# A change to a kernel

A Trainium2 kernel in raw Bass for eight cores. Each change is traced through the code before it is run; then its result is given, and at the end why.

## The inputs

From the reference program:

~~~python
kernel_name = 'mk_prb_d1_jaxref_1024_92bada'
def setup_inputs(seed: int = 0):
    np.random.seed(seed)
    _w = jnp.asarray
    def _L0_attn_setup():
        import jax, jax.numpy as jnp
        import numpy as np
        import math
        NEG_INF = -1e+38
        def wkv_scan(w, u, k, v):
            B, T, C = k.shape
            def step(carry, kv_t):
                a, b, pp = carry
                kt, vt = kv_t
                ww = u + kt
                q = jnp.maximum(pp, ww)
                e1 = jnp.exp(pp - q)
                e2 = jnp.exp(ww - q)
                y = (e1 * a + e2 * vt) / (e1 * b + e2)
                ww2 = pp + w
                q2 = jnp.maximum(ww2, kt)
                e1b = jnp.exp(ww2 - q2)
                e2b = jnp.exp(kt - q2)
                return ((e1b * a + e2b * vt, e1b * b + e2b, q2), y)
            init = (jnp.zeros((B, C), k.dtype), jnp.zeros((B, C), k.dtype), jnp.full((B, C), NEG_INF, k.dtype))
            kT = jnp.swapaxes(k, 0, 1)
            vT = jnp.swapaxes(v, 0, 1)
            _, ys = jax.lax.scan(step, init, (kT, vT))
            return jnp.swapaxes(ys, 0, 1)
        key = jax.random.key(seed)
        B, T, C = (16, 1024, 1024)
        k1, k2, k3, k4 = jax.random.split(key, 4)
        x = jax.random.normal(k1, (B, T, C), dtype=jnp.float32)
        scale = 0.02
        Wk = jax.random.normal(k2, (C, C), dtype=jnp.float32) * scale
        Wr = jax.random.normal(k3, (C, C), dtype=jnp.float32) * scale
        Wo = jax.random.normal(k4, (C, C), dtype=jnp.float32) * scale
        h = np.arange(C, dtype=np.float64)
        decay_speed = -5.0 + 8.0 * (h / (C - 1)) ** (0.7 + 1.3 * 1)
        zigzag = ((np.arange(C) + 1) % 3 - 1) * 0.5
        time_first = np.ones(C) * math.log(0.3) + zigzag
        return {'x': x, 'Wk': Wk, 'Wr': Wr, 'Wo': Wo, 'time_decay': jnp.asarray(decay_speed, dtype=jnp.float32), 'time_first': jnp.asarray(time_first, dtype=jnp.float32)}
    _L0_attn_in = _L0_attn_setup()
    def _L0_ffn_setup():
        import jax, jax.numpy as jnp
        import numpy as np
        DIM = 1024
        HIDDEN = 3072
        SCALE = 1.0 / 127.0
        def _dequant(w_int, dtype):
            return w_int.astype(dtype) * jnp.asarray(SCALE, dtype)
        key = jax.random.key(seed)
        k_x, k_g, k_u, k_d = jax.random.split(key, 4)
        x = jax.random.normal(k_x, (4, 2048, DIM), dtype=jnp.float32)
        w_gate = jax.random.randint(k_g, (HIDDEN, DIM), -127, 128, dtype=jnp.int32)
        w_up = jax.random.randint(k_u, (HIDDEN, DIM), -127, 128, dtype=jnp.int32)
        w_down = jax.random.randint(k_d, (DIM, HIDDEN), -127, 128, dtype=jnp.int32)
        return {'x': x, 'w_gate': w_gate, 'w_up': w_up, 'w_down': w_down}
    _L0_ffn_in = _L0_ffn_setup()
    _d = {
        "L0_attn_x": _L0_attn_in["x"],
        "L0_attn_Wk": _L0_attn_in["Wk"],
        "L0_attn_Wr": _L0_attn_in["Wr"],
        "L0_attn_Wo": _L0_attn_in["Wo"],
        "L0_attn_time_decay": _L0_attn_in["time_decay"],
        "L0_attn_time_first": _L0_attn_in["time_first"],
        "L0_ffn_w_gate": _L0_ffn_in["w_gate"],
        "L0_ffn_w_up": _L0_ffn_in["w_up"],
        "L0_ffn_w_down": _L0_ffn_in["w_down"],
    }
    _x0 = _d["L0_attn_x"]
    _d["L0_attn_x"] = jax.random.normal(jax.random.fold_in(jax.random.key(seed), 1), (8, 4096, 1024), dtype=_x0.dtype)
    del _x0
    return _d
~~~

## The kernel

This version passes the check below. Parts that the changes do not touch are left out, as marked.

~~~python
import numpy as np
import concourse.bass as bass
import concourse.mybir as mybir
from concourse.bass_utils import run_bass_kernel_spmd
from contextlib import ExitStack
F32 = mybir.dt.float32
BF16 = mybir.dt.bfloat16
F16 = mybir.dt.float16
I32 = mybir.dt.int32
Act = mybir.ActivationFunctionType
Alu = mybir.AluOpType
AX = mybir.AxisListType.X
NCORE = 8
T = 4096
C = 1024
HID = 3072
D = 128
TC = 512
NCH = T // TC
G = C // D
HG = HID // D
NT = TC // D
R = 4
NX = 4
# ... lines 25 to 45 stand in the diff
RING_END = []
for kind0, i0 in SLOTS:
# ... lines 48 to 62 stand in the diff
    gu_hbm = nc.dram_tensor("w_gu", [HG, D, 2048], I32, kind="ExternalInput").ap()
    kr_hbm = nc.dram_tensor("w_kr", [G, D, 2048], F32, kind="ExternalInput").ap()
    wd_hbm = nc.dram_tensor("w_dn", [D, 2, HG * 512], I32, kind="ExternalInput").ap()
    wo_hbm = nc.dram_tensor("w_o", [D, 2, G * 512], F32, kind="ExternalInput").ap()
# ... lines 67 to 81 stand in the diff
        names += [f"wd{i}" for i in range(8)] + ["wo0", "wo1", "xd0", "xd1"]
        for name in names:
            sem[name] = es.enter_context(nc.semaphore(name))
        def sb(name, shape, dt):
            return es.enter_context(nc.sbuf_tensor(name, shape, dt)).ap()
        tdt = sb("tdt", [D, G], F32)
        tft = sb("tft", [D, G], F32)
        etd = sb("etd", [D, G], F32)
        wv = sb("wv", [D, G], F32)
        ewv = sb("ewv", [D, G], F32)
        euv = sb("euv", [D, G], F32)
        eps_t = sb("eps_t", [D, 1], F32)
        nm = [sb(f"nm{i}", [D, G], F32) for i in range(2)]
        esb = sb("esb", [D, G], F32)
        kmax = sb("kmax", [D, G], F32)
        stt = sb("stt", [D, G, 2], F32)
        bnst = [sb(f"bnst{i}", [D, 12], F32) for i in range(2)]
        mv = [sb(f"mv{i}", [D, 2], F32) for i in range(2)]
        lnv = [sb(f"lnv{i}", [D, 1], F32) for i in range(2)]
        rstd = [sb(f"rstd{i}", [D, 1], F32) for i in range(2)]
        nbias = [sb(f"nbias{i}", [D, 1], F32) for i in range(2)]
        ones_t = sb("ones_t", [D, D], F16)
        ident = sb("ident", [D, D], F16)
        wd_bf = sb("wd_bf", [D, 2, HG * 512], BF16)
        wo_bf = sb("wo_bf", [D, 2, G * 512], BF16)
        ring = [sb(f"ring{i}", [D, 2048], BF16) for i in range(R)]
# ... lines 108 to 128 stand in the diff
            if NX <= l < 2 * NX:
                return sem[f"xa{l - NX}"], 16
            return sem[f"xl{l % NX}"], 16 * max(1, l // NX)
        def loaded(n):
            if n < NS:
# ... lines 134 to 140 stand in the diff
            c, j = i // 8, i % 8
            t0 = c * TC + (j % NT) * D
            return t0, (j // NT) * 512
        with nc.Block() as blk:
# ... lines 145 to 152 stand in the diff
                    t0, c0 = out_rows(i)
                    if i >= NXR:
                        sy.wait_ge(sem[f"st{i % NXR}"], 16 * (i // NXR))
                    sy.dma_start(out=xres[i % NXR],
                                 in_=x_hbm[t0:t0 + D, c0:c0 + 512]).then_inc(sem[f"xr{i % NXR}"], 16)
                def out_store(i):
                    t0, c0 = out_rows(i)
                    sy.wait_ge(sem["v_add"], i + 1)
                    sy.dma_start(out=out_hbm[t0:t0 + D, c0:c0 + 512],
                                 in_=xres[i % NXR]).then_inc(sem[f"st{i % NXR}"], 16)
                    if i + 3 < 8 * NCH:
                        res_load(i + 3)
                for l in range(2 * NX):
                    x_load(l)
                sy.dma_start(out=tdt, in_=td_hbm).then_inc(sem["io_td"], 16)
# ... lines 168 to 211 stand in the diff
            def _(gp):
                def wd_block(hg):
                    gp.dma_start(out=wd_bf[:, 0, hg * 512:(hg + 1) * 512],
                                 in_=wd_hbm[:, 0, hg * 512:(hg + 1) * 512]).then_inc(sem[f"wd{hg // 6}"], 16)
                def wo_block(k):
                    gp.dma_start(out=wo_bf[:, 0, k * 1024:(k + 1) * 1024],
                                 in_=wo_hbm[:, 0, k * 1024:(k + 1) * 1024]).then_inc(sem["wo0"], 16)
                def wd_second(k):
                    gp.dma_start(out=wd_bf[:, 1, k * 3072:(k + 1) * 3072],
                                 in_=wd_hbm[:, 1, k * 3072:(k + 1) * 3072]).then_inc(sem[f"wd{4 + k}"], 16)
                def wo_second():
                    gp.dma_start(out=wo_bf[:, 1, :], in_=wo_hbm[:, 1, :]).then_inc(sem["wo1"], 16)
                gp.wait_ge(sem["v_c"], 1)
                gp.affine_select(out=ident, in_=ones_t, pattern=[[1, D]], base=0, channel_multiplier=-1,
                                 compare_op=Alu.is_equal, fill=0.0).then_inc(sem["g_id"], 1)
                gp.wait_ge(sem["xl3"], 16)
                for n in range(NS):
                    if n >= R:
                        gp.wait_ge(*unit_done(n - R))
# ... lines 231 to 237 stand in the diff
                        wo_block(n - NS + 4)
                gp.wait_ge(sem["s_xt"], 2 * NX)
# ... lines 240 to 248 stand in the diff
                    pk, pi = SLOTS[q - 3]
                    if pk == "gu":
                        te.wait_ge(sem["v_h"], pi + 1)
                    elif pk == "kr":
                        te.wait_ge(sem["v_zA"], pi + 1)
                    else:
                        te.wait_ge(sem["s_ev"], pi + 1)
                        te.wait_ge(sem["v_ev"], pi + 1)
                def tr(l):
                    acquire("tr", l)
                    te.wait_ge(sem["s_xt"], l + 1)
                    for cb in range(G):
                        ins = te.matmul(bank("tr", l, cb // 4)[:, (cb % 4) * D:(cb % 4 + 1) * D],
                                        xt[l % 2][:, cb * D:(cb + 1) * D], ident, start=True, stop=True)
                    ins.then_inc(sem["t_tr"], 1)
                def xn_ready(c):
                    if c < 2:
# ... lines 266 to 277 stand in the diff
                                        start=(gc == 0), stop=(gc == G - 1))
                    ins.then_inc(sem[done_a], 1)
                    for gc in range(G):
# ... lines 281 to 296 stand in the diff
                        te.wait_ge(sem[f"wo{half}"], 16 if half else 64)
                    if j == 0:
                        te.wait_ge(sem["v_op"], G * (c + 1) if c else 2 * G - 1)
                    for g in range(G):
                        ins = te.matmul(ps_o[i % 2], outp[c % 2][:, g * TC + tt * D:g * TC + (tt + 1) * D],
                                        wo_bf[:, half, g * 512:(g + 1) * 512], start=False, stop=(g == G - 1))
                    ins.then_inc(sem["t_out"], 1)
                te.wait_ge(sem["g_id"], 1)
                for l in range(NT):
                    tr(l)
                xn_ready(0)
                proj("gu", 0, 0, "t_g", "t_u")
                tr(4)
                proj("gu", 1, 0, "t_g", "t_u")
                tr(5)
                proj("gu", 2, 0, "t_g", "t_u")
                tr(6)
                tr(7)
                proj("kr", 0, 0, "t_k", "t_r")
                xn_ready(1)
                for s in range(1, 2 * G):
                    for i in range(3 * s, 3 * s + 3):
# ... lines 319 to 327 stand in the diff
                        if 1 <= c < NCH - 1:
                            proj("kr", G * (c + 1) + g, c + 1, "t_k", "t_r")
                        out_unit(8 * c + g)
            @blk.scalar
            def _(sc):
                def ln_rstd(l):
                    sc.wait_ge(sem["v_bn"], l + 1)
                    sc.activation(out=lnv[l % 2], in_=mv[l % 2][:, 1:2], func=Act.Ln, bias=eps_t)
                    sc.drain()
# ... lines 337 to 342 stand in the diff
                        sc.wait_ge(sem["t_tr"], l - 1)
                    sc.wait_ge(sem["v_nb"], l + 1)
                    sc.activation(out=xt[l % 2], in_=x_tile(l), func=Act.Identity,
                                  bias=nbias[l % 2], scale=rstd[l % 2]).then_inc(sem["s_xt"], 1)
                def ln_flip(l):
# ... lines 348 to 356 stand in the diff
                    c, t = l // NT, l % NT
                    sc.wait_ge(sem["t_tr"], l + 1)
                    sc.copy(out=xn[c % 2][:, 0:4, t * D:(t + 1) * D],
                            in_=bank("tr", l, 0).rearrange("p (k t) -> p k t", t=D)).then_inc(sem["s_ev"], 1)
                def att_rec(a):
                    sc.wait_ge(sem["v_den"], a + 1)
                    sc.activation(out=den, in_=den, func=Act.Ln)
                    sc.drain()
# ... lines 365 to 370 stand in the diff
                    sc.activation(out=ek, in_=bank("kr", a, 0), func=Act.Exp, bias=nm[c % 2][:, g:g + 1])
                    sc.wait_ge(sem["t_r"], a + 1)
                    sc.activation(out=enr, in_=bank("kr", a, 1), func=Act.Exp,
                                  scale=-1.0).then_inc(sem["s_ek"], 1)
                def gate(i):
                    if i >= 3:
                        sc.wait_ge(sem["v_h"], i - 2)
# ... lines 378 to 383 stand in the diff
                ln_xt(0)
                ln_rstd(2)
                ln_xt(1)
                ln_ev(0)
                ln_rstd(3)
# ... lines 389 to 399 left out
                sc.wait_ge(sem["io_td"], 16)
                sc.activation(out=etd, in_=tdt, func=Act.Exp).then_inc(sem["s_etd"], 1)
                sc.wait_ge(sem["v_w"], 1)
                sc.activation(out=ewv, in_=wv, func=Act.Exp)
                sc.wait_ge(sem["io_tf"], 16)
                sc.activation(out=euv, in_=tft, func=Act.Exp).then_inc(sem["s_ew"], 1)
                gate(0)
                ln_ev(4)
                ln_xt(6)
                gate(1)
                ln_ev(5)
                ln_xt(7)
                gate(2)
                ln_ev(6)
                ln_ev(7)
                att_exp(0)
                for s in range(1, 2 * G):
                    for i in range(3 * s, 3 * s + 3):
                        gate(i)
                    att_rec(s - 1)
# ... lines 420 to 442 stand in the diff
                    ve.wait_ge(*x_landed(l))
                    for k in range(2):
                        ve.bn_stats(out=bnst[l % 2][:, 6 * k:6 * k + 6],
                                    in_=x_tile(l)[:, 512 * k:512 * (k + 1)])
                    ve.drain()
                    ve.bn_aggr(out=mv[l % 2], in_=bnst[l % 2]).then_inc(sem["v_bn"], 1)
                def ln_nb(l):
                    ve.wait_ge(sem["s_rstd"], l + 1)
                    if l >= 2:
                        ve.wait_ge(sem["s_xt"], l - 1)
                    ve.scalar_tensor_tensor(out=nbias[l % 2], in0=mv[l % 2][:, 0:1], scalar=-1.0,
                                            in1=rstd[l % 2], op0=Alu.mult, op1=Alu.mult).then_inc(sem["v_nb"], 1)
                def ln_ev(l):
                    c, t = l // NT, l % NT
                    ve.wait_ge(sem["t_tr"], l + 1)
                    ve.tensor_copy(xn[c % 2][:, 4:8, t * D:(t + 1) * D],
                                   bank("tr", l, 1).rearrange("p (k t) -> p k t", t=D)).then_inc(sem["v_ev"], 1)
                def att_max(a):
                    c, g = KR[a]
                    ve.wait_ge(sem["t_k"], a + 1)
                    ve.reduce_max(kmax[:, g:g + 1], bank("kr", a, 0), axis=AX)
                    ve.drain()
                    ve.scalar_tensor_tensor(out=nm[c % 2][:, g:g + 1], in0=kmax[:, g:g + 1], scalar=-1.0,
                                            in1=nm[(c + 1) % 2][:, g:g + 1],
                                            op0=Alu.mult, op1=Alu.min).then_inc(sem["v_nm"], 1)
                def att_scan(a):
                    g = KR[a][1]
                    ve.wait_ge(sem["s_es"], a + 1)
                    ve.drain()
                    ve.tensor_scalar_mul(SAB[:, :, 0], stt[:, g, :], esb[:, g:g + 1])
                    ve.wait_ge(sem["s_ek"], a + 1)
                    ve.tensor_mul(zA, ek, bank("kr", a, 1)).then_inc(sem["v_zA"], 1)
# ... lines 475 to 479 left out
                def att_den(a):
                    g = KR[a][1]
                    ve.drain()
                    ve.scalar_tensor_tensor(out=den, in0=ek, scalar=euv[:, g:g + 1], in1=SAB[:, 1, 0:TC],
                                            op0=Alu.mult, op1=Alu.add)
                    ve.scalar_tensor_tensor(out=zA, in0=zA, scalar=euv[:, g:g + 1], in1=SAB[:, 0, 0:TC],
                                            op0=Alu.mult, op1=Alu.add)
                    ve.tensor_copy(stt[:, g, :], SAB[:, :, TC])
                    ve.drain()
                    ve.scalar_tensor_tensor(out=den, in0=enr, scalar=1.0, in1=den,
                                            op0=Alu.add, op1=Alu.mult).then_inc(sem["v_den"], 1)
                def att_out(a):
                    c, g = KR[a]
                    ve.wait_ge(sem["s_rec"], a + 1)
                    ve.tensor_mul(outp[c % 2][:, g * TC:(g + 1) * TC], zA, den).then_inc(sem["v_op"], 1)
                def ffn_h(i):
                    c, hg = GU[i]
                    ve.wait_ge(sem["s_sil"], i + 1)
                    ve.wait_ge(sem["t_u"], i + 1)
# ... lines 499 to 504 stand in the diff
                    ve.tensor_add(xres[i % NXR], xres[i % NXR], ps_o[i % 2]).then_inc(sem["v_add"], 1)
                ve.memset(ones_t, 1.0)
                ve.memset(eps_t, EPS)
                ve.memset(nm[1], NM_INIT)
# ... lines 509 to 536 left out
                ffn_h(2)
# ... lines 538 to 540 left out
                for s in range(1, 2 * G):
                    att_scan(s - 1)
                    ffn_h(3 * s)
                    att_den(s - 1)
                    ffn_h(3 * s + 1)
                    ffn_h(3 * s + 2)
                    att_max(s)
                    att_out(s - 1)
                att_scan(2 * G - 1)
# ... lines 550 to 565 stand in the diff
                        if g >= 1:
# ... lines 567 to 578 stand in the diff
           L0_ffn_w_gate, L0_ffn_w_up, L0_ffn_w_down):
    x = np.asarray(L0_attn_x, dtype=np.float32)
    def cols(w, n):
        return np.asarray(w).reshape(n, D, G, D).transpose(0, 3, 2, 1)
# ... lines 583 to 586 left out
    w_gu = np.ascontiguousarray(np.stack([cols(L0_ffn_w_gate, HG), cols(L0_ffn_w_up, HG)], axis=2)
                                .reshape(HG, D, 2048).astype(np.int32))
    w_dn = np.ascontiguousarray(rows(L0_ffn_w_down, HG).astype(np.int32))
# ... lines 590 to 603 left out
~~~

## The check

Each version is built for the chip and then run in the instruction-level simulator with its race detector on. The run must end, and the outputs must be finite and agree with the reference within bounds. A version can fail by a data race, a semaphore race, a deadlock, NaN or inf, wrong values, a read of memory that it has not written, or a refusal by the build. The simulator fills memory that was never written with NaN and refuses most reads of bytes that still belong to an earlier tile.

## Change 1, to the kernel above

~~~diff
--- before.py
+++ after.py
@@ -25,21 +25,18 @@
 NXR = 4
 NM_INIT = 1.0e30
 EPS = 1e-5
+QP = HG // 2
+NPR = NCH // 2 - 1
+PPQ = 14
+CPQ = 6
 GU = [(0, 0), (0, 1), (0, 2), (1, 0), (1, 1), (1, 2)]
 for g0 in range(1, G):
     GU += [(0, 3 * g0), (1, 3 * g0), (0, 3 * g0 + 1), (1, 3 * g0 + 1), (0, 3 * g0 + 2), (1, 3 * g0 + 2)]
-GU += [(c0, h0) for c0 in range(2, NCH) for h0 in range(HG)]
 KR = [(s0 % 2, s0 // 2) for s0 in range(2 * G)] + [(c0, g0) for c0 in range(2, NCH) for g0 in range(G)]
 SLOTS = [("tr", l0) for l0 in range(NT)]
 SLOTS += [("gu", 0), ("tr", 4), ("gu", 1), ("tr", 5), ("gu", 2), ("tr", 6), ("tr", 7), ("kr", 0)]
 for s0 in range(1, 2 * G):
     SLOTS += [("gu", 3 * s0), ("gu", 3 * s0 + 1), ("gu", 3 * s0 + 2), ("kr", s0)]
-for c0 in range(NCH):
-    if c0 >= 2:
-        SLOTS += [("gu", HG * c0 + h0) for h0 in range(HG)]
-    for g0 in range(G):
-        if 1 <= c0 < NCH - 1:
-            SLOTS.append(("kr", G * (c0 + 1) + g0))
 SLOT_AT = {u: q for q, u in enumerate(SLOTS)}
 RING = []
 RING_AT = {}
@@ -48,15 +45,24 @@
     if kind0 == "tr":
         continue
     c0, row0 = GU[i0] if kind0 == "gu" else KR[i0]
-    use0 = 0 if c0 < 2 else c0 - 1
-    if (kind0, row0, use0) not in RING:
-        RING.append((kind0, row0, use0))
+    if (kind0, row0, 0) not in RING:
+        RING.append((kind0, row0, 0))
         RING_END.append(0)
-    n0 = RING.index((kind0, row0, use0))
+    n0 = RING.index((kind0, row0, 0))
     RING_AT[(kind0, i0)] = n0
     RING_END[n0] = i0 + 1
+NS = len(RING)
+for c0 in range(2, NCH):
+    for g0 in range(G):
+        RING_AT[("kr", G * c0 + g0)] = len(RING)
+        RING.append(("kr", g0, c0))
+        RING_END.append(G * c0 + g0 + 1)
+    if c0 % 2 == 0:
+        for h0 in range(HG):
+            RING_AT[("q", QP * (c0 // 2 - 1) + h0 // 2, h0 % 2)] = len(RING)
+            RING.append(("q", h0, c0))
+            RING_END.append(PPQ * (QP * (c0 // 2 - 1) + h0 // 2 + 1))
 NU = len(RING)
-NS = HG + G
 def build_nc():
     nc = bass.Bass("TRN2", target_bir_lowering=False)
     x_hbm = nc.dram_tensor("x_tm", [T, C], F32, kind="ExternalInput").ap()
@@ -67,15 +73,15 @@
     td_hbm = nc.dram_tensor("td_in", [D, G], F32, kind="ExternalInput").ap()
     tf_hbm = nc.dram_tensor("tf_in", [D, G], F32, kind="ExternalInput").ap()
     out_hbm = nc.dram_tensor("out_tm", [T, C], F32, kind="ExternalOutput").ap()
-    gu_bfd = nc.dram_tensor("gu_bfd", [HG, D, 2048], BF16, kind="Internal").ap()
+    gu_bfd = nc.dram_tensor("gu_bfd", [HG, D, 2048], F16, kind="Internal").ap()
     kr_bfd = nc.dram_tensor("kr_bfd", [G, D, 2048], BF16, kind="Internal").ap()
     es = ExitStack()
     with es:
         sem = {}
         names = ["io_td", "io_tf", "s_etd", "v_w", "s_ew", "g_id", "v_c",
-                 "t_tr", "t_g", "t_u", "t_k", "t_r", "t_out",
-                 "s_sil", "s_rstd", "s_xt", "s_ev", "s_es", "s_ek", "s_rec",
-                 "v_bn", "v_nb", "v_ev", "v_nm", "v_h", "v_zA", "v_den", "v_op", "v_add"]
+                 "t_tr", "t_g", "t_u", "t_k", "t_r", "t_out", "t_p", "g_t", "g_s",
+                 "s_sil", "s_rstd", "s_xt", "s_ev", "s_es", "s_ek", "s_rec", "s_cp", "s_sq",
+                 "v_bn", "v_nb", "v_ev", "v_nm", "v_h", "v_zA", "v_den", "v_op", "v_add", "v_cc", "v_hq"]
         names += [f"ldc{i}" for i in range(R)] + [f"ldb{i}" for i in range(R)] + [f"wb{i}" for i in range(R)]
         names += [f"xl{i}" for i in range(NX)] + [f"xa{i}" for i in range(NX)]
         names += [f"xr{i}" for i in range(NXR)] + [f"st{i}" for i in range(NXR)]
@@ -108,21 +114,37 @@
         h_act = [sb(f"h_act{i}", [D, HG * TC], BF16) for i in range(2)]
         outp = [sb(f"outp{i}", [D, G * TC], BF16) for i in range(2)]
         xn = [sb(f"xn{i}", [D, G, TC], F16) for i in range(2)]
-        x_buf = [sb(f"x_buf{i}", [D, C], F32) for i in range(NX)]
-        xt = [sb(f"xt{i}", [D, C], F16) for i in range(2)]
+        x_all = sb("x_all", [D, NX * C], F32)
+        work = sb("work", [D, 5640], F32)
         xres = [sb(f"xres{i}", [D, 512], F32) for i in range(NXR)]
-        silu = [sb(f"silu{i}", [D, TC], F32) for i in range(3)]
-        ek = sb("ek", [D, TC], F32)
-        enr = sb("enr", [D, TC], F32)
-        zA = sb("zA", [D, TC], F32)
-        den = sb("den", [D, TC], F32)
-        SAB = sb("SAB", [D, 2, TC + 4], F32)
+        x_buf = [x_all[:, i * C:(i + 1) * C] for i in range(NX)]
+        x_sum = x_all.bitcast(F16).rearrange("p (k b t) -> p k b t", k=4, b=G // 2)
+        ek, enr, zA, den = [work[:, 512 * i:512 * (i + 1)] for i in range(4)]
+        SAB = work[:, 2048:2048 + 2 * (TC + 4)].rearrange("p (a t) -> p a t", a=2)
+        silu = [work[:, 3080 + 512 * i:3080 + 512 * (i + 1)] for i in range(3)]
+        xt = [work[:, 4616 + 512 * i:4616 + 512 * (i + 1)].bitcast(F16) for i in range(2)]
+        c1b = [work[:, 512 * i:512 * (i + 1)] for i in range(2)]
+        u2b = [work[:, 1024 + 512 * i:1024 + 512 * (i + 1)] for i in range(2)]
+        u3b = [work[:, 2048 + 512 * i:2048 + 512 * (i + 1)] for i in range(2)]
+        sil21 = work[:, 3072:3584]
+        w_sum = [work[:, 3584 + 512 * i:4096 + 512 * i].bitcast(F16).rearrange("p (m j) -> p m j", m=2)
+                 for i in range(4)]
         pair = [[es.enter_context(nc.psum_tensor(f"ps{i}_{m}", [D, 512], F32)).ap() for m in range(2)]
                 for i in range(3)]
         ps_o = [es.enter_context(nc.psum_tensor(f"ps_o{i}", [D, 512], F32)).ap() for i in range(2)]
         x_first = wd_bf[:, 1, 0:2 * NX * C].bitcast(F32)
         def bank(kind, idx, m):
+            if kind == "kr" and idx >= 2 * G:
+                return pair[2 - idx % 2][m]
             return pair[SLOT_AT[(kind, idx)] % 3][m]
+        def bank_x(qd, m):
+            return pair[2 - qd % 2][m]
+        bank_v = pair[0]
+        bank_w = ps_o
+        def row_w(n):
+            return ring[n % R] if RING[n][0] == "kr" else ring[n % R].bitcast(F16)
+        def row_parts(n):
+            return row_w(n).rearrange("p (m k j) -> p m k j", m=2, k=2)
         def x_tile(l):
             return x_first[:, (l - NX) * C:(l - NX + 1) * C] if NX <= l < 2 * NX else x_buf[l % NX]
         def x_landed(l):
@@ -134,7 +156,10 @@
                 return sem[f"ldc{n % R}"], 16 * (n // R + 1)
             return sem[f"ldb{n % R}"], 16 * ((n - NS) // R + 1)
         def unit_done(n):
-            return sem["t_u" if RING[n][0] == "gu" else "t_r"], RING_END[n]
+            return sem[{"gu": "t_u", "kr": "t_r", "q": "t_p"}[RING[n][0]]], RING_END[n]
+        def flips_landed(eng, c):
+            for i in range(2):
+                eng.wait_ge(sem[f"xd{i}"], 32 * (c - 1))
         def wb_done(n):
             return sem[f"wb{n % R}"], 16 * (n // R + 1)
         def out_rows(i):
@@ -145,8 +170,11 @@
             @blk.sync
             def _(sy):
                 def x_load(l):
+                    c = l // NT
                     if l >= 2 * NX:
                         sy.wait_ge(sem["s_xt"], l - NX + 1 if l >= 3 * NX else l - 2 * NX + 1)
+                    if c >= 4 and c % 2 == 0 and l % NT == 0:
+                        sy.wait_ge(sem["t_p"], PPQ * QP * (c // 2 - 1))
                     sy.dma_start(out=x_tile(l),
                                  in_=x_hbm[l * D:(l + 1) * D, :]).then_inc(x_landed(l)[0], 16)
                 def res_load(i):
@@ -168,44 +196,46 @@
                 sy.dma_start(out=tft, in_=tf_hbm).then_inc(sem["io_tf"], 16)
                 for i in range(3):
                     res_load(i)
-                for n in range(NU + R):
-                    if n < NU:
-                        kind, row, use = RING[n]
-                        scr = gu_bfd if kind == "gu" else kr_bfd
-                        if use == 0:
-                            sy.wait_ge(*loaded(n))
-                            sy.dma_start(out=scr[row], in_=ring[n % R]).then_inc(sem[f"wb{n % R}"], 16)
-                            if 12 <= n < 12 + 2 * NX and n % 2 == 0:
-                                x_load(2 * NX + n // 2 - 6)
-                        else:
-                            sy.wait_ge(*unit_done(n - R))
-                            if n - R < NS:
-                                sy.wait_ge(*wb_done(n - R))
-                            if use == 1:
-                                sy.wait_ge(*wb_done(RING.index((kind, row, 0))))
-                            sy.dma_start(out=ring[n % R], in_=scr[row]).then_inc(sem[f"ldb{n % R}"], 16)
-                    m = n - R
-                    if m == NS - 1:
-                        for i in range(7):
-                            out_store(i)
-                    if m < NS:
-                        continue
-                    kind, row, use = RING[m]
-                    c = use + 1
-                    if kind == "kr":
-                        if row >= 1 or c == 2:
-                            out_store(8 * (c - 1) + row - 1)
-                        if c == 2 and row == 0:
-                            x_load(NT * (c + 1))
-                        if c + 1 < NCH and row in (0, 2, 4):
-                            x_load(NT * (c + 1) + row // 2 + 1)
-                    else:
-                        if row == 1:
-                            out_store(8 * (c - 1) + 7)
-                        if row == 20 and c + 2 < NCH:
-                            x_load(NT * (c + 2))
-                for i in range(8 * (NCH - 1), 8 * NCH):
-                    out_store(i)
+                def row_load(n):
+                    kind, row, c = RING[n]
+                    sy.wait_ge(*unit_done(n - R))
+                    sy.dma_start(out=row_w(n), in_=(kr_bfd if kind == "kr" else gu_bfd)[row]
+                                 ).then_inc(sem[f"ldb{n % R}"], 16)
+                for n in range(NS):
+                    kind, row, c = RING[n]
+                    sy.wait_ge(*loaded(n))
+                    sy.dma_start(out=(gu_bfd if kind == "gu" else kr_bfd)[row],
+                                 in_=row_w(n)).then_inc(sem[f"wb{n % R}"], 16)
+                    if 12 <= n < 12 + 2 * NX and n % 2 == 0:
+                        x_load(2 * NX + n // 2 - 6)
+                for i in range(R):
+                    sy.wait_ge(sem[f"wb{i}"], 16 * (NS // R))
+                n = NS
+                while n < NS + R:
+                    row_load(n)
+                    n += 1
+                for c in range(NCH):
+                    if c >= 2 and c % 2 == 0:
+                        out_store(8 * c - 1)
+                        for qd in range(QP):
+                            for r in range(2):
+                                row_load(n)
+                                n += 1
+                    for g in range(G):
+                        if 1 <= c and n < NU:
+                            row_load(n)
+                            n += 1
+                        if g >= 1:
+                            out_store(8 * c + g - 1)
+                        elif c % 2 == 1:
+                            out_store(8 * c - 1)
+                        if c + 2 < NCH and c % 2 == 0:
+                            if c >= 2 and g == 0:
+                                for t in range(NT):
+                                    x_load(NT * (c + 2) + t)
+                            if 2 <= g < 2 + NT:
+                                x_load(NT * (c + 3) + g - 2)
+                out_store(8 * NCH - 1)
                 for i in range(NXR):
                     sy.wait_ge(sem[f"st{i}"], 16 * len(range(i, 8 * NCH, NXR)))
             @blk.gpsimd
@@ -231,7 +261,7 @@
                         gp.wait_ge(*wb_done(n - R))
                     kind, row, use = RING[n]
                     src = gu_hbm if kind == "gu" else kr_hbm
-                    gp.dma_start(out=ring[n % R], in_=src[row]).then_inc(sem[f"ldc{n % R}"], 16)
+                    gp.dma_start(out=row_w(n), in_=src[row]).then_inc(sem[f"ldc{n % R}"], 16)
                     if 4 <= n < 4 + HG:
                         wd_block(n - 4)
                     if n >= NS - 4:
@@ -240,9 +270,56 @@
                 for k in range(4):
                     wd_second(k)
                 wo_second()
+                def w_sums(qd):
+                    na, nb = RING_AT[("q", qd, 0)], RING_AT[("q", qd, 1)]
+                    a, b = row_parts(na), row_parts(nb)
+                    s1, s2, s4 = w_sum[0], w_sum[1], w_sum[2 + qd % 2]
+                    gp.wait_ge(*loaded(nb))
+                    if qd >= 1:
+                        gp.wait_ge(sem["t_p"], PPQ * (qd - 1) + 6)
+                    gp.tensor_tensor(out=s1, in0=b[:, :, 0, :], in1=b[:, :, 1, :],
+                                     op=Alu.add).then_inc(sem["g_s"], 1)
+                    gp.wait_ge(*loaded(na))
+                    gp.wait_ge(sem["g_s"], 4 * qd + 1)
+                    gp.tensor_tensor(out=s2, in0=s1, in1=a[:, :, 0, :],
+                                     op=Alu.subtract).then_inc(sem["g_s"], 1)
+                    gp.tensor_tensor(out=b[:, :, 0, :], in0=a[:, :, 0, :], in1=b[:, :, 0, :],
+                                     op=Alu.subtract).then_inc(sem["g_s"], 1)
+                    gp.wait_ge(sem["g_s"], 4 * qd + 2)
+                    gp.tensor_tensor(out=s4, in0=a[:, :, 1, :], in1=s2,
+                                     op=Alu.subtract).then_inc(sem["g_s"], 1)
+                for p in range(NPR):
+                    c = 2 * p + 2
+                    lo, hi = slice(0, G // 2), slice(G // 2, G)
+                    gp.wait_ge(sem["s_xt"], NT * (c + 2))
+                    flips_landed(gp, c)
+                    flips_landed(gp, c + 1)
+                    if p == 0:
+                        gp.wait_ge(sem["v_h"], 2 * HG)
+                    gp.tensor_tensor(out=x_sum[:, 0], in0=xn[1][:, lo, :], in1=xn[0][:, lo, :],
+                                     op=Alu.subtract).then_inc(sem["g_t"], 1)
+                    gp.wait_ge(sem["g_t"], 4 * p + 1)
+                    gp.tensor_tensor(out=x_sum[:, 1], in0=xn[1][:, hi, :], in1=x_sum[:, 0],
+                                     op=Alu.subtract).then_inc(sem["g_t"], 1)
+                    w_sums(QP * p)
+                    gp.tensor_tensor(out=x_sum[:, 2], in0=xn[1][:, hi, :], in1=xn[1][:, lo, :],
+                                     op=Alu.subtract).then_inc(sem["g_t"], 1)
+                    gp.wait_ge(sem["g_t"], 4 * p + 2)
+                    gp.tensor_tensor(out=x_sum[:, 3], in0=xn[0][:, hi, :], in1=x_sum[:, 1],
+                                     op=Alu.subtract).then_inc(sem["g_t"], 1)
+                    for qd in range(QP * p + 1, QP * (p + 1)):
+                        w_sums(qd)
             @blk.tensor
             def _(te):
                 def acquire(kind, idx):
+                    if kind == "kr" and idx >= 2 * G:
+                        if idx == 2 * G:
+                            te.wait_ge(sem["v_h"], 2 * HG)
+                        c, g = KR[idx]
+                        if c >= 3 and c % 2 == 1 and g < 2:
+                            te.wait_ge(sem["v_hq"], 4 * QP * (c // 2) - (0 if g else 4))
+                        te.wait_ge(sem["v_zA"], idx - 1)
+                        return
                     q = SLOT_AT[(kind, idx)]
                     if q < 3:
                         return
@@ -266,12 +343,11 @@
                         te.wait_ge(sem["s_ev"], NT * (c + 1))
                         te.wait_ge(sem["v_ev"], NT * (c + 1))
                     else:
-                        for i in range(2):
-                            te.wait_ge(sem[f"xd{i}"], 32 * (c - 1))
+                        flips_landed(te, c)
                 def proj(kind, idx, c, done_a, done_b):
                     acquire(kind, idx)
                     n = RING_AT[(kind, idx)]
-                    w = ring[n % R]
+                    w = row_w(n)
                     te.wait_ge(*loaded(n))
                     for gc in range(G):
                         ins = te.matmul(bank(kind, idx, 0), w[:, gc * D:(gc + 1) * D], xn[c % 2][:, gc, :],
@@ -281,16 +357,88 @@
                         ins = te.matmul(bank(kind, idx, 1), w[:, C + gc * D:C + (gc + 1) * D], xn[c % 2][:, gc, :],
                                         start=(gc == 0), stop=(gc == G - 1))
                     ins.then_inc(sem[done_b], 1)
+                def product(out, w, x, start, stop):
+                    for k in range(G // 2):
+                        ins = te.matmul(out, w[:, k * D:(k + 1) * D], x[:, k, :],
+                                        start=(start and k == 0), stop=(stop and k == G // 2 - 1),
+                                        skip_group_check=True)
+                    ins.then_inc(sem["t_p"], 1)
+                def quad(p, k):
+                    qd = QP * p + k
+                    c = 2 * p + 2
+                    na, nb = RING_AT[("q", qd, 0)], RING_AT[("q", qd, 1)]
+                    a, b = row_parts(na), row_parts(nb)
+                    b11, b21, b22 = xn[0][:, 0:G // 2, :], xn[0][:, G // 2:G, :], xn[1][:, G // 2:G, :]
+                    t1, t2, t3, t4 = [x_sum[:, i] for i in range(4)]
+                    s1, s2, s4 = w_sum[0], w_sum[1], w_sum[2 + qd % 2]
+                    xg, xu = bank_x(qd, 0), bank_x(qd, 1)
+                    if k == 0:
+                        flips_landed(te, c + 1)
+                        te.wait_ge(sem["v_zA"], G * (c + 1))
+                    te.wait_ge(*loaded(na))
+                    if qd >= 2:
+                        te.wait_ge(sem["s_sq"], 4 * (qd - 2) + 3)
+                    product(xg, a[:, 0, 0, :], b11, True, False)
+                    if qd >= 2:
+                        te.wait_ge(sem["v_hq"], 4 * (qd - 2) + 3)
+                    product(xu, a[:, 1, 0, :], b11, True, False)
+                    if k == 0:
+                        te.wait_ge(sem["g_t"], 4 * p + 1)
+                    te.wait_ge(sem["g_s"], 4 * qd + 1)
+                    if qd >= 1:
+                        te.wait_ge(sem["v_cc"], CPQ * (qd - 1) + 4)
+                    product(bank_v[0], s1[:, 0, :], t1, True, False)
+                    if k == 0:
+                        te.wait_ge(sem["g_t"], 4 * p + 2)
+                    te.wait_ge(sem["g_s"], 4 * qd + 2)
+                    te.wait_ge(sem["s_cp"], CPQ * qd + 1)
+                    product(xg, s2[:, 0, :], t2, False, False)
+                    te.wait_ge(sem["s_cp"], CPQ * qd + 2)
+                    product(xu, s2[:, 1, :], t2, False, False)
+                    if qd >= 1:
+                        te.wait_ge(sem["v_cc"], CPQ * qd)
+                    product(bank_v[1], s1[:, 1, :], t1, True, False)
+                    if k == 0:
+                        te.wait_ge(sem["g_t"], 4 * p + 3)
+                    te.wait_ge(sem["g_s"], 4 * qd + 3)
+                    te.wait_ge(sem["s_cp"], CPQ * qd + 3)
+                    product(xg, b[:, 0, 0, :], t3, False, False)
+                    te.wait_ge(sem["s_cp"], CPQ * qd + 4)
+                    product(xu, b[:, 1, 0, :], t3, False, False)
+                    if k == 0:
+                        te.wait_ge(sem["v_add"], 8 * c)
+                    product(bank_w[0], a[:, 0, 1, :], b21, True, True)
+                    if k == 0:
+                        te.wait_ge(sem["g_t"], 4 * p + 4)
+                    te.wait_ge(sem["s_cp"], CPQ * qd + 5)
+                    product(xg, b[:, 0, 1, :], t4, False, True)
+                    te.wait_ge(sem["g_s"], 4 * qd + 4)
+                    te.wait_ge(sem["v_cc"], CPQ * qd + 1)
+                    product(bank_v[0], s4[:, 0, :], b22, False, True)
+                    product(bank_w[1], a[:, 1, 1, :], b21, True, True)
+                    te.wait_ge(sem["s_cp"], CPQ * qd + 6)
+                    product(xu, b[:, 1, 1, :], t4, False, True)
+                    te.wait_ge(sem["v_cc"], CPQ * qd + 3)
+                    product(bank_v[1], s4[:, 1, :], b22, False, True)
+                def h_ready(c, left):
+                    if c < 2:
+                        te.wait_ge(sem["v_h"], 2 * HG - left)
+                    else:
+                        te.wait_ge(sem["v_hq"], 4 * QP * (c // 2) - 4 * left)
                 def out_unit(i):
                     c, j = i // 8, i % 8
                     half, tt = j // NT, j % NT
                     if i >= 2:
                         te.wait_ge(sem["v_add"], i - 1)
+                    if c >= 2 and c % 2 == 0 and j < 2:
+                        te.wait_ge(sem["v_cc"], CPQ * QP * (c // 2))
                     for hg in range(HG):
                         if c == 0 and tt == 0 and hg % 6 == 0:
                             te.wait_ge(sem[f"wd{4 * half + hg // 6}"], 16 if half else 96)
-                        if j == 0 and hg in (0, HG - 1):
-                            te.wait_ge(sem["v_h"], HG * max(c + 1, 2) - (1 if hg == 0 else 0))
+                        if j == 0 and hg == 0:
+                            h_ready(c, 1)
+                        if j == 0 and hg == HG - 2:
+                            h_ready(c, 0)
                         te.matmul(ps_o[i % 2], h_act[c % 2][:, hg * TC + tt * D:hg * TC + (tt + 1) * D],
                                   wd_bf[:, half, hg * 512:(hg + 1) * 512], start=(hg == 0), stop=False)
                     if c == 0 and tt == 0:
@@ -319,9 +467,9 @@
                         proj("gu", i, GU[i][0], "t_g", "t_u")
                     proj("kr", s, KR[s][0], "t_k", "t_r")
                 for c in range(NCH):
-                    if c >= 2:
-                        for hg in range(HG):
-                            proj("gu", HG * c + hg, c, "t_g", "t_u")
+                    if c >= 2 and c % 2 == 0:
+                        for k in range(QP):
+                            quad(c // 2 - 1, k)
                     if 1 <= c < NCH - 1:
                         xn_ready(c + 1)
                     for g in range(G):
@@ -337,6 +485,9 @@
                     sc.activation(out=rstd[l % 2], in_=lnv[l % 2], func=Act.Exp,
                                   scale=-0.5).then_inc(sem["s_rstd"], 1)
                 def ln_xt(l):
+                    c = l // NT
+                    if c >= 4 and c % 2 == 0 and l % NT == 0:
+                        sc.wait_ge(sem["t_p"], PPQ * QP * (c // 2 - 1))
                     if l >= 2 * NT + 2:
                         sc.wait_ge(sem[f"xd{l % 2}"], 16 * (l // 2 - NT))
                     elif l >= 2:
@@ -348,9 +499,12 @@
                     c, t = l // NT, l % NT
                     sc.wait_ge(sem["s_xt"], l + 1)
                     if t == 0:
-                        sc.wait_ge(sem["t_u"], HG * (c - 1) if c > 2 else 2 * HG)
-                        if c == 2:
-                            sc.wait_ge(sem["t_r"], 2 * G - 1)
+                        if c < 4:
+                            sc.wait_ge(sem["t_u"], 2 * HG)
+                            sc.wait_ge(sem["t_r"], 2 * G - 1 if c == 2 else 2 * G)
+                        else:
+                            sc.wait_ge(sem["t_p"], PPQ * QP * (c // 2 - 1))
+                            sc.wait_ge(sem["t_r"], G * (c - 1))
                     sc.dma_start(out=xn[c % 2][:, :, t * D:(t + 1) * D], in_=xt[l % 2],
                                  transpose=True).then_inc(sem[f"xd{l % 2}"], 16)
                 def ln_ev(l):
@@ -365,6 +519,8 @@
                     sc.activation(out=den, in_=den, func=Act.Exp, scale=-1.0).then_inc(sem["s_rec"], 1)
                 def att_exp(a):
                     c, g = KR[a]
+                    if c >= 3 and c % 2 == 1 and g == 0:
+                        sc.wait_ge(sem["v_hq"], 4 * QP * (c // 2))
                     sc.wait_ge(sem["v_nm"], a + 1)
                     sc.activation(out=esb[:, g:g + 1], in_=nm[(c + 1) % 2][:, g:g + 1], func=Act.Exp,
                                   bias=nm[c % 2][:, g:g + 1], scale=-1.0).then_inc(sem["s_es"], 1)
@@ -378,6 +534,31 @@
                     sc.wait_ge(sem["t_g"], i + 1)
                     sc.activation(out=silu[i % 3], in_=bank("gu", i, 0), func=Act.Silu,
                                   scale=1.0 / 127.0).then_inc(sem["s_sil"], 1)
+                def quad(qd):
+                    def copied(buf, src, prod):
+                        sc.wait_ge(sem["t_p"], PPQ * qd + prod)
+                        sc.copy(out=buf, in_=src).then_inc(sem["s_cp"], 1)
+                    def silu_of(out, src):
+                        sc.activation(out=out, in_=src, func=Act.Silu,
+                                      scale=1.0 / 127.0).then_inc(sem["s_sq"], 1)
+                    if qd >= 1:
+                        sc.wait_ge(sem["v_hq"], 4 * (qd - 1) + 2)
+                    copied(c1b[0], bank_x(qd, 0), 1)
+                    copied(c1b[1], bank_x(qd, 1), 2)
+                    if qd >= 1:
+                        sc.wait_ge(sem["v_hq"], 4 * qd)
+                    copied(u2b[0], bank_x(qd, 0), 4)
+                    copied(u2b[1], bank_x(qd, 1), 5)
+                    copied(u3b[0], bank_x(qd, 0), 7)
+                    copied(u3b[1], bank_x(qd, 1), 8)
+                    sc.wait_ge(sem["v_cc"], CPQ * qd + 1)
+                    silu_of(u3b[0], u3b[0])
+                    sc.wait_ge(sem["v_cc"], CPQ * qd + 2)
+                    silu_of(c1b[0], c1b[0])
+                    sc.wait_ge(sem["t_p"], PPQ * qd + 10)
+                    silu_of(sil21, bank_x(qd, 0))
+                    sc.wait_ge(sem["v_cc"], CPQ * qd + 4)
+                    silu_of(u2b[0], u2b[0])
                 sc.wait_ge(sem["v_c"], 1)
                 ln_rstd(0)
                 ln_rstd(1)
@@ -420,23 +601,27 @@
                     att_exp(s)
                 att_rec(2 * G - 1)
                 for c in range(NCH):
-                    if c >= 2:
-                        att_rec(G * (c + 1) - 1)
-                        for hg in range(HG):
-                            gate(HG * c + hg)
+                    if c >= 2 and c % 2 == 0:
+                        sc.wait_ge(sem["v_op"], G * (c + 1))
+                        for k in range(QP):
+                            quad(QP * (c // 2 - 1) + k)
+                    late = 1 - c % 2
                     for g in range(G):
                         a = G * (c + 1) + g
-                        l = NT * (c + 2) + g // 2
+                        l = NT * (c + 2) + g - late
+                        here = c + 2 < NCH and 0 <= g - late < NT
                         if 1 <= c < NCH - 1 and g >= 1:
                             att_rec(a - 1)
-                        if c + 2 < NCH and g % 2 == 0:
+                        if here:
                             ln_rstd(l)
+                        if c + 2 < NCH and 1 <= g - late <= NT:
+                            ln_flip(l - 1)
                         if 1 <= c < NCH - 1:
                             att_exp(a)
-                        if c + 2 < NCH and g % 2 == 0:
+                        if here:
                             ln_xt(l)
-                        if c + 2 < NCH and g % 2 == 1:
-                            ln_flip(l)
+                    if 1 <= c < NCH - 1:
+                        att_rec(G * (c + 2) - 1)
             @blk.vector
             def _(ve):
                 def ln_bn(l):
@@ -499,6 +684,39 @@
                     ve.scalar_tensor_tensor(out=h_act[c % 2][:, hg * TC:(hg + 1) * TC], in0=bank("gu", i, 1),
                                             scalar=1.0 / (127.0 * 127.0), in1=silu[i % 3],
                                             op0=Alu.mult, op1=Alu.mult).then_inc(sem["v_h"], 1)
+                def quad(qd):
+                    k = qd % QP
+                    def h_tile(row, ch):
+                        return h_act[ch][:, (2 * k + row) * TC:(2 * k + row + 1) * TC]
+                    def summed(buf, src):
+                        ve.tensor_add(buf, buf, src).then_inc(sem["v_cc"], 1)
+                    def h_out(row, ch, up, sil):
+                        ve.scalar_tensor_tensor(out=h_tile(row, ch), in0=up, scalar=1.0 / (127.0 * 127.0),
+                                                in1=sil, op0=Alu.mult, op1=Alu.mult).then_inc(sem["v_hq"], 1)
+                    ve.wait_ge(sem["s_cp"], CPQ * qd + 5)
+                    summed(u3b[0], bank_v[0])
+                    ve.wait_ge(sem["t_p"], PPQ * qd + 9)
+                    summed(c1b[0], bank_w[0])
+                    ve.wait_ge(sem["s_cp"], CPQ * qd + 6)
+                    summed(u3b[1], bank_v[1])
+                    ve.wait_ge(sem["t_p"], PPQ * qd + 11)
+                    summed(u2b[0], bank_v[0])
+                    ve.wait_ge(sem["s_sq"], 4 * qd + 1)
+                    ve.wait_ge(sem["v_cc"], CPQ * qd + 3)
+                    h_out(1, 1, u3b[1], u3b[0])
+                    ve.wait_ge(sem["t_p"], PPQ * qd + 12)
+                    summed(c1b[1], bank_w[1])
+                    ve.wait_ge(sem["s_sq"], 4 * qd + 2)
+                    ve.wait_ge(sem["v_cc"], CPQ * qd + 5)
+                    h_out(0, 0, c1b[1], c1b[0])
+                    ve.wait_ge(sem["s_sq"], 4 * qd + 3)
+                    ve.wait_ge(sem["t_p"], PPQ * qd + 13)
+                    h_out(1, 0, bank_x(qd, 1), sil21)
+                    ve.wait_ge(sem["t_p"], PPQ * qd + 14)
+                    summed(u2b[1], bank_v[1])
+                    ve.wait_ge(sem["s_sq"], 4 * qd + 4)
+                    ve.wait_ge(sem["v_cc"], CPQ * qd + 6)
+                    h_out(0, 1, u2b[1], u2b[0])
                 def res_add(i):
                     ve.wait_ge(sem[f"xr{i % NXR}"], 16 * (i // NXR + 1))
                     ve.wait_ge(sem["t_out"], i + 1)
@@ -550,16 +768,15 @@
                 att_den(2 * G - 1)
                 att_out(2 * G - 1)
                 for c in range(NCH):
-                    if c >= 1:
-                        res_add(8 * c - 1)
-                    if c >= 2:
-                        att_out(G * (c + 1) - 1)
-                        for hg in range(HG):
-                            ffn_h(HG * c + hg)
+                    if c >= 2 and c % 2 == 0:
+                        for k in range(QP):
+                            quad(QP * (c // 2 - 1) + k)
+                    late = 1 - c % 2
                     for g in range(G):
                         a = G * (c + 1) + g
-                        l = NT * (c + 2) + g // 2
-                        if c + 2 < NCH and g % 2 == 0:
+                        l = NT * (c + 2) + g - late
+                        here = c + 2 < NCH and 0 <= g - late < NT
+                        if here:
                             ln_bn(l)
                         if 1 <= c < NCH - 1:
                             att_max(a)
@@ -567,12 +784,14 @@
                             res_add(8 * c + g - 1)
                         if 1 <= c < NCH - 1 and g >= 1:
                             att_out(a - 1)
-                        if c + 2 < NCH and g % 2 == 0:
+                        if here:
                             ln_nb(l)
                         if 1 <= c < NCH - 1:
                             att_scan(a)
                             att_den(a)
-                res_add(8 * NCH - 1)
+                    if 1 <= c < NCH - 1:
+                        att_out(G * (c + 2) - 1)
+                    res_add(8 * c + 7)
     return nc
 def kernel(L0_attn_x, L0_attn_Wk, L0_attn_Wr, L0_attn_Wo,
            L0_attn_time_decay, L0_attn_time_first,
~~~

### Trace

1. Hunks in order.
- Tables: `RING` holds 32 first-use rows, then for c=2..7 eight kr rows, plus 24 "q" rows when c is even. The total is 32+3·40=152.
- `gu_bfd` becomes F16. New semaphores are t_p, g_t, g_s, s_cp, s_sq, v_cc and v_hq.
- SBUF: `x_all` and `work` replace separate tensors, with aliases x_sum, c1b, u2b, u3b, sil21 and w_sum.
- PSUM: kr index 16 and later, and the quads, use pair[1] and pair[2]; `bank_v` is pair[0] and `bank_w` is ps_o.
- Sync has a new load/store order. Gpsimd forms the sums. Tensor, scalar and vector gain `quad`. LayerNorm and attention slots move.

2. Space. The old work set was 4·2048+4128+3·2048+2·2048=22560 bytes; `work` is 5640·4=22560, so nothing grows. `x_all` is 16384 bytes, as before. xt starts at 4616·4=18464=32·577 and 20512=32·641, keeping 32-byte alignment within the tensor for the transposing DMA.

3. Is the arithmetic right? T1=xn1lo−xn0lo, T2=xn1hi−T1, T3=xn1hi−xn1lo, T4=xn0hi−T2. S1=b0+b1, S2=S1−a0, S3=a0−b0, S4=a1−S2. Bank xg takes P1, +S2T2 (U2), +S3T3 (U3), +b1·T4, which is U3−A22(T2−B21)=C21. c1b+bank_w=C11, u3b+S1T1=C22, and u2b+(S1T1+S4·b22)=C12. `h_out(row, ch)` files these under (0,0), (1,1), (1,0) and (0,1) correctly. Integer sums up to 508 are exact in F16; T roundings cost about 2^-11 each.

4. The product count per quad is 14: xg, xu, v0, xg, xu, v1, xg, xu, w0, xg, v0, w1, xu, v1. This matches PPQ. s_cp is 6, v_cc is 6, s_sq is 4, v_hq is 4.

5. Can an accumulation overrun a copy? Products 4, 5, 7, 8, 10 and 13 wait s_cp +1, +2, +3, +4, +5 and +6, one copy each. Product 11 waits v_cc+1, the first read of v0; product 14 waits v_cc+3. Only the first matmul of products 1, 2, 3, 6, 9 and 12 has start, each in its own bank, so no `first_mm` clears another group; the Trainium skill's PSUM page allows a synchronised read mid-group.

6. Do banks get reused too early? xg at qd waits s_sq 4(qd−2)+3 (sil21's read), and xu waits v_hq 4(qd−2)+3 (C21's read). v0 waits v_cc 6(qd−1)+4. v1 waits v_cc 6qd. w0 and w1 follow those same waits, and for k=0 `te.wait_ge(sem["v_add"], 8 * c)`. out_unit(16) and (17) wait v_cc 72.

7. kr 16 lands in pair[2], but kr 15 sits at slot 11+60=71, 71%3=2, also pair[2], and `idx - 1` asks only v_zA≥15. Is att 15 still reading? Before kr 16, Tensor issues out_unit(7), which waits v_add≥6. Vector issues res_add(5) after att_scan(15), and that zA product waited for Scalar's s_ek 16. The in-order Vector queue closes the gap.

8. kr 24 uses pair[2], last used by qd 10: it waits v_hq 44. kr 25 uses pair[1], last qd 11: it waits 48. Quad 12 waits v_zA 40 before using these banks.

9. Aliases. c1b, u2b and u3b overlay ek, enr, zA, den and SAB. Scalar enters quads at c=2 after v_op≥24, the last reader of chunk 2's attention. Chunk 3's att_exp waits v_hq 48 before writing ek again; Vector's SAB writes follow its own quads. sil21 spans 3072..3584, touching SAB's last 8 columns and silu[0], both idle then.

10. w_sum[2] covers 4608..5120 and w_sum[3] covers 5120..5632, over xt. Gpsimd first waits s_xt≥16 and `flips_landed(gp, c + 1)`; xt is next written by ln_xt(16), which waits t_p≥168. silu is covered by v_h≥48. x_sum over x_all: x_load(16) waits t_p≥168, and later chunk-4 loads follow on that queue.

11. Sums within Gpsimd. S1 waits t_p 14(qd−1)+6, after Tensor last read the previous S1 and S2. S2 waits g_s 4qd+1, so S3's in-place write to b follows S1's read. S4 waits g_s 4qd+2. Its buffer alternates, and that wait covers product 11 of qd−2. The Trainium skill's GPSIMD page says consecutive Pool instructions are no barrier between cores; the dependent ones here have waits, and each core stays on its own partitions.

12. Ring order. Loads 32..35 wait t_u/t_r ends and all `wb` at 128. At c=1, row_load(36+g) waits kr chunk 2's g. Numbers 40..43 are the first four q rows. At c=2, 24 loads, 44..67, end with kr 64..67, waiting t_p 14·11 then 14·12. c=2 and c=3 load 68..83, with 80..83 again q rows. c=6 ends at 148, then 148..151 finish. The edited b slot is replaced only after its quad's fourteenth product.

13. Does sync deadlock? At c=1 g=0, row_load(36) precedes out_store(7); kr 16 needs flips of chunk 2 (Scalar at c=0) and v_add 6, and res_load(9) has gone out already. Before quads, out_store(15) needs only c=1's end. x_load(12) at c=0 g=2 wants s_xt≥9, met by ln_xt(8) at g=1; x_load(20) at c=2 g=2 wants 17, met by ln_xt(16). The last out_store(63) follows res_add(63). No cycle appears.

14. Does a quad deadlock? Scalar's copies need t_p 1, 2, 4, 5, 7, 8; product 8 needs only s_cp 4. v_cc1 needs s_cp 5, v_cc3 s_cp 6, and product 14 v_cc3. The chain is acyclic. The next quad's c1b copy waits v_hq 4(qd−1)+2, the (0,0) result, and u2b waits v_hq 4qd.

15. xn. Flip 16 waits t_p 168 and t_r 24 (kr chunk 2 done); flip 20 waits t_r 32 (kr chunk 3). `h_ready` asks 47, or 44, before row 0, and the full count at hg=22, before rows 22 and 23. h_act is rewritten by Vector after res_add(8c−1), hence after its matmuls.

16. Operands. Each `summed` has one PSUM input, Gpsimd touches SBUF only, and int32→F16 casts stay on the Gpsimd queue. The Trainium skill does not say how `skip_group_check` is treated.

17. Weighing: no fault was found. The riskiest access is w_sum over xt, closed by `flips_landed(gp, c + 1)` and ln_xt's t_p wait; next is kr 16 over kr 15, closed through v_add. The forecast is a pass, with residual doubt about precision and unseen lines.

Verdict before the run: it passes the check (chance of passing: 80 in 100).

### Result

The version passed the check. It also gave the right result on a Trainium2 chip.

## Why change 1 passed

A near version failed with a data race:

~~~text
RaceCondition: Single-core race (core 0)
WRITE(work) without proper synchronization with prior op READ(work) which is DVE instruction #404, but this WRITE is only synchronized with DVE instructions through #403.
Prior Instruction I-10715 : DVE TensorTensor out=[dt.bfloat16@outp0_set+3584:[[4096, 128], [1, 512]]] in=[dt.float32@work_set+1024:[[5640, 128], [1, 512]], dt.float32@work_set+1536:[[5640, 128], [1, 512]]] op=AluOpType.mult  update:S[v_op]++1
Current Instruction I-8594 : ACT TensorCopy out=[dt.float32@work_set+1024:[[5640, 128], [1, 512]]] in=[dt.float32@ps2_0_set:[[512, 128], [1, 512]]]  update:S[s_cp]++1
~~~

From that version to this one:

~~~diff
--- before.py
+++ after.py
@@ -603,4 +603,5 @@
                 for c in range(NCH):
                     if c >= 2 and c % 2 == 0:
+                        sc.wait_ge(sem["v_op"], G * (c + 1))
                         for k in range(QP):
                             quad(QP * (c // 2 - 1) + k)
~~~

Two addresses decide it. In `work`, `zA` is columns 1024..1535 and `den` 1536..2047; `u2b[0]` and `u2b[1]` are the same columns. The last `att_out` before a quad reads both on Vector, while Scalar's first quad copies into `u2b`.

Scalar's earlier `att_rec(23)` waits `v_den` 24. That covers `att_den`'s reads of `ek` and `enr`, so the `c1b` copies are safe, but `att_out(23)` comes after it on Vector. The line `sc.wait_ge(sem["v_op"], G * (c + 1))` asks 24 at c=2, 40 at c=4 and 56 at c=6, each the count that the last `att_out` brings.

The near version lacks exactly that line. Its message names the pair: a DVE mult reading `work_set+1024` and `+1536`, updating `v_op`, then an ACT copy writing `work_set+1024` from `ps2_0_set`, updating `s_cp`. The output `outp0_set+3584` is group 7 of an even chunk, likely chunk 2 before quad 0. "Only through #403" fits a `v_den` wait (likely `att_den`'s last instruction). In that version `if qd >= 1` leaves quad 0 without a `v_hq` wait.

The rule, from the message and the code: a write over another engine's operand needs a wait that covers that reader's completion. The passing version also ran correctly on a Trainium2 chip.

The trace in hindsight. Step 9 decided it: "Scalar enters quads at c=2 after v_op≥24" is the line that the near version lacks. Step 17 ranked `w_sum` over `xt` and kr 16 over kr 15 as the riskiest accesses; the near run broke at `u2b` over `zA`.

One false count, harmless: step 12, "c=6 ends at 148, then 148..151 finish". The c=6 quad loop loads 124..147, and 148..151 load in the g loop of the same chunk, so c=6 ends at 151.

Step 11 is short on S4. The last read of its buffer is product 14, `product(bank_v[1], s4[:, 1, :], b22, False, True)`, not product 11. The `g_s` wait counts only Gpsimd's own sums. What covers the readers of quad qd−2 is the wait before S1, `gp.wait_ge(sem["t_p"], PPQ * (qd - 1) + 6)`, which needs all fourteen products of that quad.

The pass settles the doubt in steps 16 and 17 on `skip_group_check`, precision and the left-out lines, for this input.

To carry over. When separate buffers become overlapping views of one tensor, list for each first write through a new view the last reader through the old one on another engine, and find the wait that covers that reader's completion; a wait on an earlier instruction of that engine is not enough.
